# A change to a kernel

A Trainium2 kernel in raw Bass. Each change is traced through the code before it is run; then its result is given, and at the end why.

## The inputs

From the reference program:

~~~python
kernel_name = 'mk_adaln_d2_jaxref_r8_28c836'
~~~

The reference program's inputs, by name, type and shape:

~~~text
L0_attn_x: float32 [8, 256, 128]
L0_attn_w_qkv: float32 [384, 128]
L0_attn_w_gated: float32 [128, 128]
L0_attn_w_proj: float32 [128, 128]
L0_attn_gn_weight: float32 [128]
L0_attn_gn_bias: float32 [128]
L0_ffn_Wg: float32 [128, 8]
L0_ffn_W1: float32 [8, 128, 512]
L0_ffn_b1: float32 [8, 512]
L0_ffn_W2: float32 [8, 512, 128]
L0_ffn_b2: float32 [8, 128]
L0_c: float32 [8, 128]
L0_wmod: float32 [128, 768]
L1_attn_Wq: float32 [128, 128]
L1_attn_Wk: float32 [128, 128]
L1_attn_Wv: float32 [128, 128]
L1_attn_Wo: float32 [128, 128]
L1_ffn_router_w: float32 [8, 128]
L1_ffn_router_b: float32 [8]
L1_ffn_gate_w: float32 [8, 512, 128]
L1_ffn_up_w: float32 [8, 512, 128]
L1_ffn_down_w: float32 [8, 128, 512]
L1_c: float32 [8, 128]
L1_wmod: float32 [128, 768]
~~~

## The kernel

This version passes the check below. Parts that the changes do not touch are left out, as marked.

~~~python
from contextlib import ExitStack
from itertools import zip_longest
import numpy as np
import concourse.bass as bass
from concourse import mybir
F32 = mybir.dt.float32
BF16 = mybir.dt.bfloat16
I32 = mybir.dt.int32
U32 = mybir.dt.uint32
ALU = mybir.AluOpType
ACT = mybir.ActivationFunctionType
AX_X = mybir.AxisListType.X
P = 128
NB, T, C = 8, 256, 128
H, HD = 16, 8
E, F = 8, 512
TOK = NB * T
NT = TOK // P
KT = T // P
FK = F // P
CHOICES = 2
TILES = (CHOICES * TOK + E * (P - 1)) // P
RING = 4
EPS = 1e-5
FLOOR = 0.25
BIG = 3.0e38
PARTS = 3
HALF_ROWS = 64
MAX_ROW = 48
HH = H // 2
SLOTS = 12
MAX_LATE = 3
LAST_LOADS = 4
LANES = 4
STACKS = 4
TWO_ONES = float(np.array([0x3F803F80], np.uint32).view(np.float32)[0])
CONST_COLS = [("ident", P), ("causal", P), ("same_head", P),
# ... lines 38 to 43 left out
CONST_N = _o
D_MAJOR = np.arange(C).reshape(H, HD).T.reshape(-1)
# ... lines 46 to 79 left out
def rows_by_output(w):
    return w.reshape(2, 2, 4, HD, C).transpose(0, 2, 1, 3, 4).reshape(C, C)
def uses_of(r):
    return (TILES - r + RING - 1) // RING
LAYER0_TOTAL = {
    **dict.fromkeys(("x_t_ps", "h_t", "v_ps", "x_mid", "out_ps", "w_out", "o_t", "h_mul",
                     "h2_ps", "h2_t", "logits_ps", "logits", "qk_ps", "var", "rstd",
                     "mix3_", "mixed_x", "v_"), NB),
    **dict.fromkeys(("stats", "mv", "xh", "h_tok", "mix1_", "mixed"), 2 * NB),
# ... lines 89 to 105 left out
        for base in (name[:at], name[:at - 1]):
# ... lines 107 to 116 left out
def at_least(eng, sem, count, base=0):
    if count > 0:
        eng.wait_ge(sem, count + base)
def cnt(b):
    return max(0, min(b + 1, NB))
def adaln_layers(nc, ins, out):
    ctx = ExitStack()
    with ctx:
        def sb(name, shape, dt=F32):
            return ctx.enter_context(nc.sbuf_tensor(name, [P] + shape, dt))
        def dram(name, shape, dt=F32):
            return nc.dram_tensor(name, shape, dt, kind="Internal").ap()
        handle = Named(lambda name: ctx.enter_context(nc.semaphore(name)))
        sem = Named(lambda name: handle["%s%s" % split_layer(name)[::2]])
        base = Named(lambda name: LAYER0_TOTAL[split_layer(name)[0]] * split_layer(name)[1]
                     if split_layer(name)[0] in LAYER0_TOTAL else 0)
        X = sb("X", [NT, C])
# ... lines 134 to 171 left out
        V = sb("V", [2, KT, 8 * 48])
# ... lines 173 to 188 left out
        den_inv = sb("den_inv", [4, 8])
        logits = sb("logits", [E, NT])
        r_max = sb("r_max", [NT])
        r_min = sb("r_min", [NT])
# ... lines 193 to 265 left out
        bank = [ctx.enter_context(nc.psum_tensor(f"bank{i}", [P, 512], F32)) for i in range(4)]
        pair = [ctx.enter_context(nc.psum_tensor(f"pair{i}", [P, 1024], F32)) for i in range(2)]
        P0, P1, P2, Y0 = bank
        HIDDEN = P1[:, :], P2[:, :]
        UP = Y0[:, :], pair[0][:, 0:512]
        Y_ROWS = pair[0][:, 512:512 + C], pair[1][:, 0:C]
# ... lines 272 to 282 left out
        def is_diagonal(g):
            return g % 3 != 1
# ... lines 285 to 288 left out
        LAG = {0: dict(scores=1, back=2, route=3, last=4, logits=4), 1: dict(max_rows=2, mods=3, back=4, logits=5, last=5)}
        def stages(l, s):
            got = {"front": s, "next": s + 1} | {k: s - v for k, v in LAG[l].items()}
            return {k: (b if 0 <= b < NB else None) for k, b in got.items()}
        def group_at(s, g, lead):
            k = SLOTS * s + g - lead
            return divmod(k, SLOTS) if 0 <= k < NB * SLOTS else (None, None)
        EXP_LEAD = SLOTS + MAX_LATE + SLOTS + SLOTS // 2
        MAX_LEAD = SLOTS + MAX_LATE
        STEPS = {l: range(-1, NB + LAG[l]["last"]) for l in range(2)}
        @block.sync
        def _(sp):
# ... lines 301 to 382 left out
            for s in STEPS[1]:
                b = stages(1, s)
                if b["mods"] is not None:
                    load_mod(1, b["mods"])
                if b["logits"] is not None:
                    store_h(1, b["logits"])
                if b["front"] is not None:
                    store_parts(1, b["front"])
                    load_stacks(1, b["front"])
            load_gb(1)
            ov = out.rearrange("b (k p) c -> p b k c", p=P)
# ... lines 394 to 405 left out
        def _(pe):
# ... lines 407 to 429 left out
            def project_v(l, b, ps):
                for k in range(KT):
                    i = pe.matmul(ps[:, k * P:(k + 1) * P], h_t[:, b % 2, k * P:(k + 1) * P], w_v[:, :],
                                  start=True, stop=True)
                if l == 0:
                    i = pe.matmul(ps[:, T:2 * T], w_gate[:, :], h_t[:, b % 2], start=True, stop=True)
                i.then_inc(sem[f"v_ps{l}"], 1)
# ... lines 437 to 480 left out
            def average_heads(b):
# ... lines 482 to 484 left out
                pe.matmul(P2[:, 0:2], const("head_avg"), gn_mv[:, :], start=True, stop=True).then_inc(sem["gn_avg_ps"], 1)
            def project_out(l, b):
                pe.wait_ge(sem[f"o_t{l}"], base[f"o_t{l}"] + b + 1)
                pe.wait_ge(sem[f"w_out{l}"], base[f"w_out{l}"] + b + 1)
                for k in range(KT):
                    i = pe.matmul(P1[:, k * P:(k + 1) * P], o_t[:, b % 2, k * P:(k + 1) * P], w_out[:, b % 2, :],
                                  start=True, stop=True)
                i.then_inc(sem[f"out_ps{l}"], 1)
            def transpose_h2(l, b):
                pe.wait_ge(sem[f"h_tok{l}"], base[f"h_tok{l}"] + 2 * (b + 1))
                for k in range(KT):
                    i = pe.transpose(P0[:, k * P:(k + 1) * P], h_tok[:, b % 2, k], const("ident"))
                i.then_inc(sem[f"h2_ps{l}"], 1)
# ... lines 498 to 512 left out
            for s in STEPS[0]:
                b = stages(0, s)
                a, m, z, y = b["front"], b["scores"], b["back"], b["route"]
                if a is not None:
                    at_least(pe, sem["rot_a"], cnt(s - 1))
# ... lines 518 to 550 left out
                if z is not None:
                    at_least(pe, sem["rot_b"], cnt(s))
                    at_least(pe, sem["k_tok"], cnt(s - 1))
                    project_out(0, z)
                if m is not None:
                    retention_pv(m, 2)
# ... lines 557 to 582 left out
            def expert_tiles(l):
                def transpose_rows(n, r, uses):
                    pe.wait_ge(sem[f"gathered{r}_{l}"], base[f"gathered{r}_{l}"] + 16 * (uses + 1))
                    pe.transpose(P0[:, 0:P], x_rows[:, r, :], const("ident")).then_inc(sem[f"x_t_e_ps{l}"], 1)
                def first(n, r):
                    pe.wait_ge(sem[f"x_t{l}"], base[f"x_t{l}"] + n + 1)
                    pe.wait_ge(sem[f"w_now{l}"], base[f"w_now{l}"] + 2 * n + 2)
                    if l == 0:
                        at_least(pe, sem["act_hid0"], n - 1)
                    at_least(pe, sem[f"hid_t{l}"], n - 1, base[f"hid_t{l}"])
                    for which, (banks, done) in enumerate(((HIDDEN, f"hidden_ps{l}"), (UP, "up_ps"))[:l + 1]):
                        for k in range(FK):
                            at = banks if l == 1 or k < FK // 2 else UP
                            i = pe.matmul(at[r % 2][:, k * P:(k + 1) * P], w_now[:, r % 2, which, k * P:(k + 1) * P],
                                          x_t[:, r % 2, :], start=True, stop=True)
                        i.then_inc(sem[done], 1)
                def second(n, r):
                    at_least(pe, sem[f"y_rows{l}"], n - 1, base[f"y_rows{l}"])
                    pe.wait_ge(sem[f"w2_now{l}"], base[f"w2_now{l}"] + (n + 1) * (2 - l))
                    if l == 0:
                        pe.wait_ge(sem["act_hid0"], n + 1)
                    pe.wait_ge(sem[f"hid_t{l}"], base[f"hid_t{l}"] + n + 1)
                    for k in range(FK):
                        i = pe.matmul(Y_ROWS[r % 2], hid_t[:, r % 2, k * P:(k + 1) * P], w2_now[:, r % 2, k, :],
                                      start=(k == 0), stop=(k == FK - 1))
                    i.then_inc(sem[f"y_ps{l}"], 1)
                def step(n, r, uses):
                    first(n, r)
                    if exists(n + 1):
                        transpose_rows(n + 1, (r + 1) % RING, uses + (r + 1) // RING)
                    if exists(n - 1):
                        second(n - 1, (r - 1) % RING)
                transpose_rows(0, 0, 0)
                all_tiles(step)
                second(TILES - 1, (TILES - 1) % RING)
# ... lines 618 to 663 left out
                    at_least(pe, sem["softmax_y"], b - 1)
# ... lines 665 to 667 left out
                    out = 2 * t0 + a * P
                    i = pe.matmul(bank[32 * n:32 * n + 32, out:out + P], v_packed[b % 4][:, s0 // P, at:at + 32],
                                  probs[:, g % 4, n * P:(n + 1) * P], start=(g == 0), stop=(g == SLOTS - 1),
                                  skip_group_check=True)
                i.then_inc(sem["pv_1"], 1)
            def max_to_rows(b):
                pe.wait_ge(sem["max_parts"], 2 * (b + 1))
                for k in range(KT):
                    i = pe.transpose(P0[0:2 * H, k * 64:(k + 1) * 64].bitcast(BF16), max_parts[:, b % 2, k], ident_b[:, :])
                i.then_inc(sem["max_t_ps"], 1)
            def output_by_token(b):
                pe.wait_ge(sem["softmax_y"], b + 1)
                for k in range(4):
                    i = pe.transpose(P1[:, k * P:(k + 1) * P], y_keep[:, b % 2, k * P:(k + 1) * P], const("ident"))
                i.then_inc(sem["y_tok_ps"], 1)
            def output_by_channel(b):
                pe.wait_ge(sem["y_tok"], b + 1)
                for k in range(KT):
                    i = pe.transpose(P1[:, k * P:(k + 1) * P], y_tok[:, k, :], const("ident"))
                i.then_inc(sem["o_t_ps"], 1)
            for s in STEPS[1]:
                b = stages(1, s)
                a, mx, z, y = b["front"], b["max_rows"], b["back"], b["logits"]
                for g in range(SLOTS):
                    w, i = group_at(s, g, EXP_LEAD - 1)
                    m, j = group_at(s, g, MAX_LEAD - 1)
                    for _ in zip_longest(exp_scores(w, i) if w is not None else (), max_scores(m, j) if m is not None else ()):
                        pass
                    if m is not None:
                        max_mask(m, j)
                    w, i = group_at(s, g, EXP_LEAD + 2)
                    if w is not None:
                        softmax_pv(w, i)
                    if g == 0 and a is not None:
                        at_least(pe, sem["max_t"], cnt(s - 3))
                        at_least(pe, sem["logits1"], cnt(s - 6), base["logits1"])
                        transpose_x(1, a)
                    if g == 1 and a is not None:
                        project_qk(1, a)
                    if g == 1 and z is not None:
                        at_least(pe, sem["v_1"], cnt(s - 1), base["v_1"])
                        output_by_token(z)
                    if g == 4 and mx is not None:
                        at_least(pe, sem["part1_1"], cnt(s), base["part1_1"])
                        at_least(pe, sem["rest1_1"], cnt(s), base["rest1_1"])
                        at_least(pe, sem["logits1"], cnt(s - 6), base["logits1"])
                        max_to_rows(mx)
                    if g == 4 and z is not None:
                        output_by_channel(z)
                    if g == 6 and z is not None:
                        project_out(1, z)
                    if g == 7 and y is not None:
                        at_least(pe, sem["part1_1"], cnt(s), base["part1_1"])
                        at_least(pe, sem["rest1_1"], cnt(s), base["rest1_1"])
                        at_least(pe, sem["max_t"], cnt(s - 2))
                        at_least(pe, sem["logits1"], cnt(s - 6), base["logits1"])
                        transpose_h2(1, y)
                    if g == 8 and a is not None:
                        at_least(pe, sem["x_mid1"], cnt(s - 4), base["x_mid1"])
                        project_v(1, a, P1)
                    if g == 9 and y is not None:
                        route_logits(1, y)
            routing(1)
            expert_tiles(1)
        @block.vector
        def _(ve):
            def norm_stats(l, which, b):
                tag = f"{l}_{which}"
                for k in range(KT):
                    ve.bn_stats(stats[:, which, k], X[:, b * KT + k, :]).then_inc(sem[f"stats{tag}"], 1)
                ve.wait_ge(sem[f"stats{tag}"], base[f"stats{tag}"] + 2 * (b + 1))
                for k in range(KT):
                    ve.bn_aggr(mv[:, which, k], stats[:, which, k]).then_inc(sem[f"mv{tag}"], 1)
                ve.wait_ge(sem[f"mv{tag}"], base[f"mv{tag}"] + 2 * (b + 1))
                ve.tensor_scalar(var_eps[:, which, :], mv[:, which, :, 1], EPS, None, ALU.add).then_inc(sem[f"var{tag}"], 1)
            def norm_apply(l, which, b):
                tag = f"{l}_{which}"
                ve.wait_ge(sem[f"rstd{tag}"], base[f"rstd{tag}"] + b + 1)
                if which == 0:
                    at_least(ve, sem[f"x_t_ps{l}"], cnt(b - 2), base[f"x_t_ps{l}"])
                else:
                    at_least(ve, sem[f"h_mul{l}"], cnt(b - 2), base[f"h_mul{l}"])
                for k in range(KT):
                    ve.tensor_scalar(xh[:, which, b % 2, k], X[:, b * KT + k, :], mv[:, which, k, 0:1], rstd[:, which, k:k + 1],
                                     ALU.subtract, ALU.mult).then_inc(sem[f"xh{tag}"], 1)
            def read_logits(l, b):
                ve.wait_ge(sem[f"logits_ps{l}"], base[f"logits_ps{l}"] + b + 1)
                dst = logits[:, :, b * KT:(b + 1) * KT].rearrange("p e k -> p k e")
                src = (P2, P0)[l][:, 0:KT * E].rearrange("p (k e) -> p k e", e=E)
                if l == 0:
                    ve.tensor_copy(dst, src).then_inc(sem[f"logits{l}"], 1)
                else:
                    ve.tensor_tensor(dst, src, router_b[:, :].unsqueeze(1).broadcast_to((P, KT, E)), ALU.add)\
                      .then_inc(sem[f"logits{l}"], 1)
            def add_to_x(l, b):
                ve.wait_ge(sem[f"out_ps{l}"], base[f"out_ps{l}"] + b + 1)
                xs = X[:, b * KT:(b + 1) * KT, :]
                ve.tensor_tensor(xs, P1[:, 0:T].rearrange("p (k c) -> p k c", k=KT), xs, ALU.add)\
                  .then_inc(sem[f"x_mid{l}"], 1)
# ... lines 767 to 820 left out
            norm_stats(0, 0, 0)
            norm_apply(0, 0, 0)
            ve.wait_ge(sem["mod_t_ps"], 1)
            kinds = lambda t: t.rearrange("p l (n k) b -> p l n k b", k=3)
# ... lines 825 to 838 left out
            for s in STEPS[0]:
                b = stages(0, s)
                a, m, z, y = b["front"], b["scores"], b["back"], b["route"]
                if b["logits"] is not None:
                    read_logits(0, b["logits"])
                if z is not None:
                    group_stats(z)
                if m is not None:
                    mask_scores(m, 0)
                if y is not None:
                    norm_apply(0, 1, y)
                if m is not None:
                    mask_scores(m, 1)
# ... lines 852 to 855 left out
                if z is not None:
                    group_apply(z)
                n = b["next"]
                if n is not None and n > 0:
                    if n == 1:
# ... lines 861 to 865 left out
                if n is not None and n > 0:
                    norm_apply(0, 0, n)
                if m is not None:
                    mask_scores(m, 3)
# ... lines 870 to 874 left out
            def routing(l):
# ... lines 876 to 882 left out
                L = logits[:, :, :]
                ve.wait_ge(sem[f"logits{l}"], base[f"logits{l}"] + NB)
                if l == 0:
                    ve.wait_ge(sem["bf16_consts"], 5)
# ... lines 887 to 959 left out
            def expert_tiles(l):
                def copy_second(n, r):
                    e = ve.value_load(tile_exp[0:1, bass.ds(n, 1)], min_val=0, max_val=E - 1)
                    ve.tensor_copy(w2_now[:, r % 2], W2[:, bass.ds(e, 1), :, :].rearrange("p e k c -> p (e k) c"))\
                      .then_inc(sem[f"w2_now{l}"], 1)
                    if l == 0:
                        ve.tensor_copy(b2_now[:, r % 2, :], B2[:, bass.ds(e, 1), :]).then_inc(sem["w2_now0"], 1)
                def keep_rows(n, r, uses):
                    if l == 0:
                        ve.wait_ge(sem["w2_now0"], 2 * n + 2)
                    at_least(ve, sem[(f"tile_out{r}", f"scattered{r}_1")[l]], 16 * uses)
                    ve.wait_ge(sem[f"y_ps{l}"], base[f"y_ps{l}"] + n + 1)
                    if l == 0:
                        ve.tensor_tensor(y_rows[:, r, :], Y_ROWS[r % 2], b2_now[:, r % 2, :], ALU.add).then_inc(sem["y_rows0"], 1)
                    else:
                        ve.tensor_copy(y_rows[:, r, :], Y_ROWS[r % 2]).then_inc(sem["y_rows1"], 1)
                def step(n, r, uses):
                    at_least(ve, sem[f"y_ps{l}"], n - 1, base[f"y_ps{l}"])
                    if l == 0:
                        ve.wait_ge(sem["w_now0"], 2 * n + 2)
                        ve.wait_ge(sem["hidden_ps0"], n + 1)
                        for k in range(FK // 2):
                            i = ve.tensor_scalar(hid_t[:, r % 2, k * P:(k + 1) * P], HIDDEN[r % 2][:, k * P:(k + 1) * P],
                                                 b_now[:, r, k:k + 1], 0.0, ALU.add, ALU.max)
                        i.then_inc(sem["hid_t0"], 1)
                    else:
                        ve.wait_ge(sem["act_hid1"], base["act_hid1"] + n + 1)
                        ve.wait_ge(sem["up_ps"], n + 1)
                        ve.tensor_tensor(hid_t[:, r % 2, :], UP[r % 2], hid_g[:, r % 2, :], ALU.mult).then_inc(sem["hid_t1"], 1)
                    if exists(n - 1):
                        keep_rows(n - 1, (r - 1) % RING, uses - (r == 0))
                    if l == 0:
                        at_least(ve, sem["y_rows0"], n)
                    if exists(n + 1):
                        copy_second(n + 1, r + 1)
                ve.wait_ge(sem[f"tile_exp{l}"], base[f"tile_exp{l}"] + 1)
                ve.wait_ge(sem[f"experts{l}_in"], 16 * (2 * E + 2 * (l == 0)))
                copy_second(0, 0)
                all_tiles(step)
                keep_rows(TILES - 1, (TILES - 1) % RING, (TILES - 1) // RING)
            def mix(l, b):
                for k in range(KT):
                    ve.wait_ge(sem[f"mix1_{l}"], base[f"mix1_{l}"] + 2 * b + k + 1)
                    at_least(ve, sem[f"mix3_{l}"], b, base[f"mix3_{l}"])
                    ve.scalar_tensor_tensor(out=y_mix2[:, k, :], in0=y_pair[:, b % 2, 1, k],
                                            scalar=weight[:, 1, b * KT + k:b * KT + k + 1], in1=y_mix[:, k, :],
                                            op0=ALU.mult, op1=ALU.add).then_inc(sem[f"mixed{l}"], 1)
            def mix_into_x(l, b):
                ve.wait_ge(sem[f"mix3_{l}"], base[f"mix3_{l}"] + b + 1)
                xs = X[:, b * KT:(b + 1) * KT, :]
                ve.tensor_tensor(xs, xs, y_mix3[:, :, :], ALU.add).then_inc(sem[f"mixed_x{l}"], 1)
            routing(0)
            expert_tiles(0)
            def max_of(b, g):
                ve.wait_ge(sem["scores_max"], SLOTS * b + g + 1)
                if g == 0:
                    at_least(ve, sem["max_parts"], 2 * b)
                ps = pair[0][:, (g % 2) * 512:(g % 2 + 1) * 512]
                a, i = divmod(g, SLOTS // 2)
                if i < 2:
                    ve.tensor_reduce(row_max[:, 0, HH * a + 4 * i:HH * a + 4 * i + 4], ps.rearrange("p (h s) -> p h s", h=4),
                                     AX_X, ALU.max).then_inc(sem["maxed"], 1)
                else:
                    at = HH * a + 2 * (i - 2)
                    ve.tensor_reduce(row_max[:, 1, at:at + 2], ps.rearrange("p (h s) -> p h s", h=2), AX_X, ALU.max)\
                      .then_inc(sem["maxed"], 1)
            def split_max(b):
                ve.wait_ge(sem["maxed"], SLOTS * (b + 1))
                at_least(ve, sem["max_t_ps"], cnt(b - 2))
                hi, lo = (max_parts[:, b % 2].rearrange("p k (h r) -> p r k h", r=2)[:, r] for r in range(2))
                ve.tensor_scalar(hi, row_max[:, :, :], -1.0, None, ALU.mult).then_inc(sem["max_hi"], 1)
                ve.wait_ge(sem["max_hi"], b + 1)
                ve.scalar_tensor_tensor(out=lo, in0=row_max[:, :, :], scalar=-1.0, in1=hi, op0=ALU.mult, op1=ALU.subtract)\
                  .then_inc(sem["max_parts"], 2)
            def rest_of_qk(b):
                ve.wait_ge(sem["part1_1"], base["part1_1"] + b + 1)
                at_least(ve, sem["part3_1"], cnt(b - 2), base["part3_1"])
                ve.tensor_tensor(rest[:, b % 2, :], P0[:, :], parts[:, b % 2, 0, :], ALU.subtract).then_inc(sem["rest1_1"], 1)
            def divide(b):
                ve.wait_ge(sem["y_tok_ps"], b + 1)
                by_head = P1[:, :].rearrange("p (r x) -> p r x", x=16)
                ve.reciprocal(den_inv[:, :, :].rearrange("p k r -> p (k r)"), by_head[:, :, HD]).then_inc(sem["den_inv"], 1)
                ve.wait_ge(sem["den_inv"], b + 1)
                at_least(ve, sem["o_t_ps"], b)
                ve.tensor_tensor(y_tok[:, :, :].rearrange("p k c -> p (k c)").rearrange("p (r x) -> p r x", x=HD), by_head[:, :, 0:HD],
                                 den_inv[:, :, :].rearrange("p k r -> p (k r)").unsqueeze(2).broadcast_to((P, 32, HD)), ALU.mult)\
                  .then_inc(sem["y_tok"], 1)
            for s in STEPS[1]:
                b = stages(1, s)
                a, z, y, n = b["front"], b["back"], b["logits"], b["next"]
                if s == -1:
                    mix(0, 0)
                    mix_into_x(0, 0)
                    ve.wait_ge(sem["mixed_x0"], 1)
                    norm_stats(1, 0, 0)
                    mix(0, 1)
                    norm_apply(1, 0, 0)
                    mix_into_x(0, 1)
                for g in range(SLOTS):
                    m, i = group_at(s, g, MAX_LEAD)
                    if m is not None:
                        max_of(m, i)
                        if i == SLOTS - 1:
                            split_max(m)
                    if g == 0 and n is not None and n > 0:
                        ve.wait_ge(sem["mixed_x0"], n + 1)
                        norm_stats(1, 0, n)
                    if g == 2 and a is not None:
                        rest_of_qk(a)
                    if g == 2 and z is not None:
                        divide(z)
                    if g == 5 and n is not None and n > 0:
                        norm_apply(1, 0, n)
                    if g == 9 and 0 <= s and s + 2 < NB:
                        mix(0, s + 2)
                    if g == 7 and z is not None:
                        add_to_x(1, z)
                        ve.wait_ge(sem["x_mid1"], base["x_mid1"] + z + 1)
                        norm_stats(1, 1, z)
                    if g == 9 and z is not None:
                        norm_apply(1, 1, z)
                    if g == 10 and y is not None:
                        read_logits(1, y)
                    if g == 11 and 0 <= s and s + 2 < NB:
                        mix_into_x(0, s + 2)
            routing(1)
            expert_tiles(1)
            for b in range(NB + 2):
                if b < NB:
                    for k in range(KT):
                        i = b * KT + k
                        ve.wait_ge(sem["mix1_1"], base["mix1_1"] + i + 1)
                        ve.scalar_tensor_tensor(out=last_mix2[:, i, :], in0=last_pair[:, 1, i, :], scalar=weight[:, 1, i:i + 1],
                                                in1=last_mix1[:, i, :], op0=ALU.mult, op1=ALU.add).then_inc(sem["mixed1"], 1)
                if b >= 2:
                    xs = slice((b - 2) * KT, (b - 1) * KT)
                    ve.wait_ge(sem["mix3_1"], base["mix3_1"] + b - 1)
                    ve.tensor_tensor(X[:, xs, :], X[:, xs, :], last_mix3[:, xs, :], ALU.add).then_inc(sem["mixed_x1"], 1)
        @block.scalar
        def _(act):
            def modulate(l, b):
                act.wait_ge(sem[f"x_t_ps{l}"], base[f"x_t_ps{l}"] + b + 1)
                at_least(act, sem[f"v_ps{l}"], cnt(b - 2), base[f"v_ps{l}"])
                if b == 0 and l == 0:
                    act.wait_ge(sem["mod_t"], 8)
                act.activation(h_t[:, b % 2], P0[:, 0:T], ACT.Identity, bias=mod_t[:, l, 0, b:b + 1],
                               scale=mod_t[:, l, 1, b:b + 1]).then_inc(sem[f"h_t{l}"], 1)
            def split_heads(b):
                act.wait_ge(sem["qk0"], b + 1)
                at_least(act, sem["scores0"], 4 * cnt(b - 2))
                for j in range(4):
                    i = act.activation(q_heads[b % 2][:, j, :], qk[:, b % 3, 0:T], ACT.Copy, scale=const("quad")[:, j:j + 1])
                i.then_inc(sem["q_heads"], 1)
            def first_part(l, b):
                at_least(act, sem[f"parts_out{l}_{b % 2}"], 16 * (b // 2), base[f"parts_out{l}_{b % 2}"])
                act.wait_ge(sem["qk_ps1"], base["qk_ps1"] + b + 1)
                act.copy(parts[:, b % 2, 0, :], P0[:, :]).then_inc(sem["part1_1"], 1)
            def second_part(l, b):
                act.wait_ge(sem[f"rest1_{l}"], base[f"rest1_{l}"] + b + 1)
                act.copy(parts[:, b % 2, 1, :], rest[:, b % 2, :]).then_inc(sem[f"part2_{l}"], 1)
            def keep_h2(l, b):
                act.wait_ge(sem[f"h2_ps{l}"], base[f"h2_ps{l}"] + b + 1)
                at_least(act, sem[f"logits_ps{l}"], b, base[f"logits_ps{l}"])
                act.copy(h2_t[:, :], P0[:, 0:T]).then_inc(sem[f"h2_t{l}"], 1)
            for l in range(2):
                act.dma_start(c_t[:, l, :], ins[f"c_t{l}"]).then_inc(sem["c_in"], 16)
# ... lines 1126 to 1135 left out
            for s in STEPS[0]:
                b = stages(0, s)
                a, m, z, y = b["front"], b["scores"], b["back"], b["route"]
                if a is not None:
                    modulate(0, a)
# ... lines 1141 to 1176 left out
            def expert_tiles(l):
                def keep_x_t(n, r):
                    act.wait_ge(sem[f"x_t_e_ps{l}"], base[f"x_t_e_ps{l}"] + n + 1)
                    act.copy(x_t[:, r % 2, :], P0[:, 0:P]).then_inc(sem[f"x_t{l}"], 1)
                def copy_first(n, r, e):
                    if l == 0:
                        act.copy(b_now[:, r, :], B1[:, bass.ds(e, 1), :].rearrange("p e k -> p (e k)")).then_inc(sem["w_now0"], 1)
                        act.copy(w_now[:, r % 2, 0, :], W1[:, bass.ds(e, 1), :].rearrange("p e f -> p (e f)"))\
                           .then_inc(sem["w_now0"], 1)
                    else:
                        act.copy(w_now[:, r % 2, 0, :], W1[:, bass.ds(e, 1), :].rearrange("p e f -> p (e f)"))\
                           .then_inc(sem["w_now1"], 1)
                        act.copy(w_now[:, r % 2, 1, :], W_up[:, bass.ds(e, 1), :].rearrange("p e f -> p (e f)"))\
                           .then_inc(sem["w_now1"], 1)
                def expert_of(n):
                    return act.value_load(tile_exp[0:1, bass.ds(n, 1)], min_val=0, max_val=E - 1)
                def step(n, r, uses):
                    e = expert_of(n + 2) if exists(n + 2) else None
                    if l == 0:
                        act.wait_ge(sem["w_now0"], 2 * n + 2)
                        act.wait_ge(sem["hidden_ps0"], n + 1)
                        at_least(act, sem["y_ps0"], n - 1)
                        for k in range(FK // 2, FK):
                            i = act.activation(hid_t[:, r % 2, k * P:(k + 1) * P], UP[r % 2][:, k * P:(k + 1) * P],
                                               ACT.Relu, bias=b_now[:, r, k:k + 1])
                        i.then_inc(sem["act_hid0"], 1)
                    else:
                        at_least(act, sem["hid_t1"], n - 1, base["hid_t1"])
                        act.wait_ge(sem["hidden_ps1"], base["hidden_ps1"] + n + 1)
                        act.activation(hid_g[:, r % 2, :], HIDDEN[r % 2], ACT.Silu).then_inc(sem["act_hid1"], 1)
                    if exists(n + 1):
                        keep_x_t(n + 1, r + 1)
                    if exists(n + 2):
                        copy_first(n + 2, (r + 2) % RING, e)
                act.wait_ge(sem[f"tile_exp{l}"], base[f"tile_exp{l}"] + 1)
                act.wait_ge(sem[f"experts{l}_in"], 16 * (2 * E + 2 * (l == 0)))
                if l == 1:
                    act.wait_ge(sem["up_in"], 16 * E)
                for n in range(2):
                    copy_first(n, n, expert_of(n))
                    if n == 0:
                        keep_x_t(0, 0)
                all_tiles(step)
            def gap_exp_of(l):
                act.wait_ge(sem[f"gap{l}"], base[f"gap{l}"] + 1)
                act.activation(gap_exp[:, :], gap[:, :], ACT.Exp).then_inc(sem[f"gap_exp{l}"], 1)
            def mix1(l, b):
                act.wait_ge(sem[f"pair_in{l}_{b % 2}"], base[f"pair_in{l}_{b % 2}"] + 64 * (b // 2 + 1))
                act.wait_ge(sem[f"weights{l}"], base[f"weights{l}"] + 1)
                for k in range(KT):
                    at_least(act, sem[f"mixed{l}"], 2 * (b - 1) + k + 1, base[f"mixed{l}"])
                    act.activation(y_mix[:, k, :], y_pair[:, b % 2, 0, k], ACT.Copy, scale=weight[:, 0, b * KT + k:b * KT + k + 1])\
                       .then_inc(sem[f"mix1_{l}"], 1)
            act.wait_ge(sem["scores0"], 4 * NB)
            b2 = ins["b2"].rearrange("(a e) c -> a (e c)", a=1)
            act.dma_start(B2[:, :, :].rearrange("p e c -> p (e c)"), b2.broadcast_to((P, E * C))).then_inc(sem["experts0_in"], 16)
            gap_exp_of(0)
            expert_tiles(0)
            act.wait_ge(sem["y_ps0"], TILES)
            act.wait_ge(sem["w_now0"], 2 * TILES)
            act.wait_ge(sem["w2_now0"], 2 * TILES)
            for s in STEPS[1]:
                b = stages(1, s)
                a, z, mx, y = b["front"], b["back"], b["max_rows"], b["logits"]
                def keep_v():
                    act.wait_ge(sem["v_ps1"], base["v_ps1"] + a + 1)
                    if a == 0:
                        act.wait_ge(sem["v_ones"], 8)
                    at_least(act, sem["pv_1"], SLOTS * cnt(a - 4), base["pv_1"])
                    to = v_packed[a % 4].rearrange("p k (q x) -> p (k q) x", q=8)
                    got = P1[:, 0:T].rearrange("p (k a j n d) -> p (k a) n j d", k=KT, a=2, j=2, n=4)
                    for j in range(2):
                        i = act.copy(to[:, :, 32 * j:32 * j + HD].rearrange("p (m n) d -> p m n d", n=4), got[:, :, :, j])
                    i.then_inc(sem["v_1"], 1)
                def stack_max(b):
                    act.wait_ge(sem["max_t"], b + 1)
                    at_least(act, sem["scores_exp"], SLOTS * cnt(b - STACKS))
                    for a in range(2):
                        rows = slice(a * HALF_ROWS + MAX_ROW, (a + 1) * HALF_ROWS)
                        act.dma_start(q_half[rows, b % STACKS, :].rearrange("p (h t) -> p h t", h=HH),
                                     max_t[a * H:(a + 1) * H, b % 2, :].unsqueeze(1).broadcast_to((H, HH, T)))\
                          .then_inc(sem[f"max_in{b % 2}"], 16)
                if s == -1:
                    mix1(0, 0)
                    mix1(0, 1)
                if 0 <= s - 1 < E:
                    load_expert(1, s - 1)
                for g in range(SLOTS):
                    w, i = group_at(s, g, EXP_LEAD)
                    if w is not None:
                        act.wait_ge(sem["scores_exp"], SLOTS * w + i + 1)
                        at_least(act, sem["pv_1"], SLOTS * w + i - 3, base["pv_1"])
                        act.activation(probs[:, i % 4, :], half_bank(i), ACT.Exp, scale=float(HD) ** -0.5)\
                           .then_inc(sem["exped"], 1)
                    if g == 0 and a is not None:
                        modulate(1, a)
                    if g == 0 and z is not None:
                        act.wait_ge(sem["pv_1"], base["pv_1"] + SLOTS * (z + 1))
                        at_least(act, sem["y_tok_ps"], cnt(z - 2))
                        act.copy(y_keep[:, z % 2, :], (Y0, P2)[z % 2][:, :]).then_inc(sem["softmax_y"], 1)
                    if g == 2 and a is not None:
                        first_part(1, a)
                    if g == 3 and a is not None:
                        second_part(1, a)
                    if g == 4 and mx is not None:
                        act.wait_ge(sem["max_t_ps"], mx + 1)
                        at_least(act, sem[f"max_in{mx % 2}"], 32 * (mx // 2))
                        act.copy(max_t[0:2 * H, mx % 2, :], P0[0:2 * H, 0:P].bitcast(BF16)).then_inc(sem["max_t"], 1)
                    if g == 5 and mx is not None:
                        stack_max(mx)
                    if g == 5 and z is not None:
                        act.wait_ge(sem["o_t_ps"], z + 1)
                        at_least(act, sem["out_ps1"], cnt(z - 2), base["out_ps1"])
                        act.copy(o_t[:, z % 2, :], P1[:, 0:T]).then_inc(sem["o_t1"], 1)
                    if g == 7 and 0 <= s and s + 2 < NB:
                        mix1(0, s + 2)
                    if g == 8 and y is not None:
                        keep_h2(1, y)
                    if g == 9 and a is not None:
                        keep_v()
            gap_exp_of(1)
            expert_tiles(1)
            act.wait_ge(sem["weights1"], base["weights1"] + 1)
            for i in range(NT):
                if i % (NT // LAST_LOADS) == 0:
                    act.wait_ge(sem[f"last_in{i // (NT // LAST_LOADS)}"], 32)
                act.activation(last_mix1[:, i, :], last_pair[:, 0, i, :], ACT.Copy, scale=weight[:, 0, i:i + 1])\
                   .then_inc(sem["mix1_1"], 1)
        @block.gpsimd
        def _(gp):
            def inverse_root(l, which, b):
                gp.wait_ge(sem[f"var{l}_{which}"], base[f"var{l}_{which}"] + b + 1)
                gp.tensor_tensor(rstd[:, which, :], var_eps[:, which, :], half_neg[:, :], ALU.pow)\
                  .then_inc(sem[f"rstd{l}_{which}"], 1)
            def modulate_rows(l, b):
                gp.wait_ge(sem[f"xh{l}_1"], base[f"xh{l}_1"] + 2 * (b + 1))
                gp.wait_ge(sem[f"mod_bc{b % 4}_{l}"], base[f"mod_bc{b % 4}_{l}"] + 16 * (b // 4 + 1))
                wide = lambda k: mod_bc[:, b % 4, k * C:(k + 1) * C].unsqueeze(1).broadcast_to((P, KT, C))
                at_least(gp, sem[f"h_stored{l}_{b % 2}"], 16 * (b // 2), base[f"h_stored{l}_{b % 2}"])
                at_least(gp, sem[f"h2_ps{l}"], cnt(b - 2), base[f"h2_ps{l}"])
                gp.tensor_tensor(h_tmp[:, :, :], xh[:, 1, b % 2], wide(2), ALU.mult).then_inc(sem[f"h_mul{l}"], 1)
                gp.wait_ge(sem[f"h_mul{l}"], base[f"h_mul{l}"] + b + 1)
                gp.tensor_tensor(h_tok[:, b % 2], h_tmp[:, :, :], wide(1), ALU.add).then_inc(sem[f"h_tok{l}"], 2)
            def scale_w_out(l, b):
                if b == 0 and l == 0:
                    gp.wait_ge(sem["late_in"], 16 * 5)
                if b == 0 and l == 1:
                    gp.wait_ge(sem["w1_in"], 48)
                gp.wait_ge(sem[f"mod_bc{b % 4}_{l}"], base[f"mod_bc{b % 4}_{l}"] + 16 * (b // 4 + 1))
                at_least(gp, sem[f"out_ps{l}"], cnt(b - 2), base[f"out_ps{l}"])
                gp.tensor_tensor(w_out[:, b % 2, :], w_proj[:, :], mod_bc[:, b % 4, 0:C], ALU.mult).then_inc(sem[f"w_out{l}"], 1)
            def third_part(l, b):
                gp.wait_ge(sem[f"part2_{l}"], base[f"part2_{l}"] + b + 1)
                gp.tensor_tensor(parts[:, b % 2, 2, :], rest[:, b % 2, :], parts[:, b % 2, 1, :], ALU.subtract)\
                  .then_inc(sem[f"part3_{l}"], 1)
            gp.wait_ge(sem["first_memsets"], 3)
            inverse_root(0, 0, 0)
            for r in range(4):
                gp.memset(v_wide[r][:, :, :], 0.0).then_inc(sem["v_clear"], 1)
            gp.memset(ones_b[:, :], 1.0).then_inc(sem["bf16_consts"], 1)
            gp.wait_ge(sem["consts_in"], 16)
            for dst, name in ((before_b, "before"), (iota_b, "iota"), (ident_b, "ident"), (tile_id_b, "tile_id")):
# ... lines 1339 to 1343 left out
            for s in STEPS[0]:
                b = stages(0, s)
                a, m, z, y, n = b["front"], b["scores"], b["back"], b["route"], b["next"]
                if z is not None:
                    scale_w_out(0, z)
# ... lines 1349 to 1360 left out
                if n is not None and n > 0:
                    inverse_root(0, 0, n)
                if y is not None:
                    modulate_rows(0, y)
                if z is not None:
                    inverse_root(0, 1, z)
            def expert_tiles(l):
                def gather(n):
                    at_least(gp, sem[f"x_t_e_ps{l}"], n - RING + 1, base[f"x_t_e_ps{l}"])
                    gp.indirect_dma_start(out=x_rows[:, n % RING, :], out_offset=None, in_=h_d[l],
                                          in_offset=bass.IndirectOffsetOnAxis(ap=src_row[:, n:n + 1], axis=0))\
                      .then_inc(sem[f"gathered{n % RING}_{l}"], 16)
                def scatter(n):
                    gp.wait_ge(sem[f"y_rows{l}"], base[f"y_rows{l}"] + n + 1)
                    gp.indirect_dma_start(out=ye_d[l], out_offset=bass.IndirectOffsetOnAxis(ap=dst_row[:, n:n + 1], axis=0),
                                          in_=y_rows[:, n % RING, :], in_offset=None)\
                      .then_inc(sem[f"scattered{n % RING}_{l}"], 16)
                gp.wait_ge(sem[f"gap{l}"], base[f"gap{l}"] + 4)
                gp.tensor_tensor(hot_vals[:, :, 1, :], hot_tile[:, :, :],
                                 tile_id_b[:, :].unsqueeze(2).broadcast_to((P, CHOICES * NT, TILES)), ALU.mult)\
                  .then_inc(sem[f"hot_vals{l}"], 1)
                gp.wait_ge(sem[f"src_row{l}"], base[f"src_row{l}"] + 1)
                for r in range(2):
                    gp.wait_ge(sem[f"h_stored{l}_{r}"], base[f"h_stored{l}_{r}"] + 16 * (NB // 2))
                for n in range(RING):
                    gather(n)
                if l == 1:
                    gp.wait_ge(sem["dst_row1"], base["dst_row1"] + 1)
                for n in range(TILES):
                    if n + RING < TILES:
                        gather(n + RING)
                    if l == 1:
                        scatter(n)
                if l == 0:
                    gp.wait_ge(sem["y_rows0"], TILES)
            def gather_pair(b, i):
                a, k = i // KT, i % KT
                if b == 0 and i == 0:
                    for r in range(RING):
                        gp.wait_ge(sem[f"tile_out{r}"], 16 * uses_of(r))
                at_least(gp, sem["mixed0"], 2 * cnt(b - 2))
                gp.indirect_dma_start(out=y_pair[:, b % 2, a, k], out_offset=None, in_=ye_d[0],
                                      in_offset=bass.IndirectOffsetOnAxis(
                                          ap=slot_i[:, a * NT + b * KT + k:a * NT + b * KT + k + 1], axis=0))\
                  .then_inc(sem[f"pair_in0_{b % 2}"], 16)
            def mix3(l, b):
                if b == 0:
                    gp.wait_ge(sem[f"gb_bc{l}"], base[f"gb_bc{l}"] + 16)
                gp.wait_ge(sem[f"mixed{l}"], base[f"mixed{l}"] + 2 * (b + 1))
                at_least(gp, sem[f"mixed_x{l}"], b, base[f"mixed_x{l}"])
                gp.tensor_tensor(y_mix3[:, :, :], y_mix2[:, :, :], gb_bc[:, b, :].unsqueeze(1).broadcast_to((P, KT, C)),
                                 ALU.mult).then_inc(sem[f"mix3_{l}"], 1)
            expert_tiles(0)
            for r in range(4):
                gp.memset(v_packed[r][:, :, :], 1.0).then_inc(sem["v_ones"], 1)
            gp.wait_ge(sem["v_ones"], 4)
            for r in range(4):
                gp.memset(v_packed[r].rearrange("p k (q x) -> p (k q) x", q=8)[:, :, 16:32], 0.0).then_inc(sem["v_ones"], 1)
            for s in STEPS[1]:
                b = stages(1, s)
                a, z, n = b["front"], b["back"], b["next"]
                if s == -1:
                    for c in range(2):
                        for i in range(CHOICES * KT):
                            gather_pair(c, i)
                    mix3(0, 0)
                    inverse_root(1, 0, 0)
                    mix3(0, 1)
                for g in range(SLOTS):
                    w, i = group_at(s, g, EXP_LEAD)
                    if w is not None and is_diagonal(i):
                        gp.wait_ge(sem["exped"], SLOTS * w + i + 1)
                        cells = probs[:, i % 4, :].rearrange("p (n t) -> p n t", t=P)
                        gp.affine_select(out=cells, in_=cells, compare_op=ALU.is_ge, fill=0.0, base=0,
                                         pattern=[[0, 4], [1, P]], channel_multiplier=-1)\
                          .then_inc(sem["probs_causal"], 1)
                    if g in (0, 1, 3, 5) and 0 <= s and s + 2 < NB:
                        gather_pair(s + 2, (0, 1, 3, 5).index(g))
                    if g == 1 and n is not None and n > 0:
                        inverse_root(1, 0, n)
                    if g == 2 and z is not None:
                        scale_w_out(1, z)
                    if g == 4 and a is not None:
                        third_part(1, a)
                    if g == 10 and 0 <= s and s + 2 < NB:
                        mix3(0, s + 2)
                    if g == 7 and z is not None:
                        inverse_root(1, 1, z)
                    if g == 10 and z is not None:
                        modulate_rows(1, z)
            expert_tiles(1)
            gp.wait_ge(sem["gb_bc1"], base["gb_bc1"] + 16)
            for b in range(NB):
                rows = slice(b * KT, (b + 1) * KT)
                gp.wait_ge(sem["mixed1"], base["mixed1"] + 2 * (b + 1))
                gp.tensor_tensor(last_mix3[:, rows, :], last_mix2[:, rows, :],
                                 gb_bc[:, b, :].unsqueeze(1).broadcast_to((P, KT, C)), ALU.mult).then_inc(sem["mix3_1"], 1)
def kernel(**inputs):
    import concourse.bacc as bacc
    from concourse.bass_utils import run_bass_kernel_spmd
    a = {k: np.asarray(v) for k, v in inputs.items()}
    pair_swap = np.arange(C) ^ 1
    w_qkv = a["L0_attn_w_qkv"]
    q_w, k_w, v_w = w_qkv[0:C], w_qkv[C:2 * C], w_qkv[2 * C:]
    order = D_MAJOR
    consts, rotary = shape_constants()
    arrays = {
        "x": a["L0_attn_x"],
        "consts": consts, "rotary": rotary,
        "c_t0": a["L0_c"].T, "c_t1": a["L1_c"].T,
        "wmod0": a["L0_wmod"], "wmod1": a["L1_wmod"],
        "w_qk0": np.concatenate([q_w.T, k_w.T], 1),
        "w_qks": np.concatenate([q_w[pair_swap].T, k_w[pair_swap].T], 1),
        "w_v0": v_w.T,
        "w_gate": a["L0_attn_w_gated"].T,
        "w_proj0": a["L0_attn_w_proj"].T,
        "gn": np.stack([a["L0_attn_gn_weight"], a["L0_attn_gn_bias"]], 1),
        "router_w0": a["L0_ffn_Wg"],
        "w1": a["L0_ffn_W1"], "b1": a["L0_ffn_b1"].reshape(E, FK, P).transpose(2, 0, 1), "w2": a["L0_ffn_W2"], "b2": a["L0_ffn_b2"],
        "w_qk1": np.concatenate([a["L1_attn_Wq"][order].T, a["L1_attn_Wk"][order].T], 1),
        "w_v1": a["L1_attn_Wv"].T,
        "w_proj1": rows_by_output(a["L1_attn_Wo"].T),
        "router_w1": a["L1_ffn_router_w"].T, "router_b": a["L1_ffn_router_b"],
        "gate_w": a["L1_ffn_gate_w"].transpose(0, 2, 1),
        "up_w": a["L1_ffn_up_w"].transpose(0, 2, 1),
        "down_w": a["L1_ffn_down_w"].transpose(0, 2, 1),
    }
    arrays = {k: np.ascontiguousarray(v) for k, v in arrays.items()}
    nc = bacc.Bacc("TRN2", target_bir_lowering=False, num_devices=1)
    ins = {k: nc.dram_tensor(f"in_{k}", v.shape, mybir.dt.from_np(v.dtype), kind="ExternalInput").ap()
           for k, v in arrays.items()}
    out = nc.dram_tensor("out_x", (NB, T, C), F32, kind="ExternalOutput").ap()
# ... lines 1493 to 1496 left out
~~~

## The check

Each version is built for the chip and then run in the instruction-level simulator with its race detector on. The run must end, and the outputs must be finite and agree with the reference within bounds. A version can fail by a data race, a semaphore race, a deadlock, NaN or inf, wrong values, a read of memory that it has not written, or a refusal by the build. The simulator fills memory that was never written with NaN and refuses most reads of bytes that still belong to an earlier tile.

## Change 1, to the kernel above

~~~diff
--- before.py
+++ after.py
@@ -712,17 +712,17 @@
                         at_least(pe, sem["rest1_1"], cnt(s), base["rest1_1"])
                         at_least(pe, sem["logits1"], cnt(s - 6), base["logits1"])
                         max_to_rows(mx)
-                    if g == 4 and z is not None:
+                    if g == 5 and z is not None:
                         output_by_channel(z)
-                    if g == 6 and z is not None:
-                        project_out(1, z)
                     if g == 7 and y is not None:
                         at_least(pe, sem["part1_1"], cnt(s), base["part1_1"])
                         at_least(pe, sem["rest1_1"], cnt(s), base["rest1_1"])
                         at_least(pe, sem["max_t"], cnt(s - 2))
                         at_least(pe, sem["logits1"], cnt(s - 6), base["logits1"])
                         transpose_h2(1, y)
-                    if g == 8 and a is not None:
+                    if g == 7 and z is not None:
+                        project_out(1, z)
+                    if g == 9 and a is not None:
                         at_least(pe, sem["x_mid1"], cnt(s - 4), base["x_mid1"])
                         project_v(1, a, P1)
                     if g == 9 and y is not None:
@@ -1052,36 +1052,34 @@
                     mix_into_x(0, 0)
                     ve.wait_ge(sem["mixed_x0"], 1)
                     norm_stats(1, 0, 0)
-                    mix(0, 1)
                     norm_apply(1, 0, 0)
-                    mix_into_x(0, 1)
                 for g in range(SLOTS):
                     m, i = group_at(s, g, MAX_LEAD)
                     if m is not None:
                         max_of(m, i)
                         if i == SLOTS - 1:
                             split_max(m)
-                    if g == 0 and n is not None and n > 0:
+                    if g == 2 and a is not None:
+                        rest_of_qk(a)
+                    if g == 3 and z is not None:
+                        divide(z)
+                    if g == 4 and n is not None and n > 0:
+                        mix(0, n)
+                    if g == 6 and n is not None and n > 0:
+                        mix_into_x(0, n)
+                    if g == 7 and n is not None and n > 0:
                         ve.wait_ge(sem["mixed_x0"], n + 1)
                         norm_stats(1, 0, n)
-                    if g == 2 and a is not None:
-                        rest_of_qk(a)
-                    if g == 2 and z is not None:
-                        divide(z)
-                    if g == 5 and n is not None and n > 0:
-                        norm_apply(1, 0, n)
-                    if g == 9 and 0 <= s and s + 2 < NB:
-                        mix(0, s + 2)
-                    if g == 7 and z is not None:
+                    if g == 8 and z is not None:
                         add_to_x(1, z)
                         ve.wait_ge(sem["x_mid1"], base["x_mid1"] + z + 1)
                         norm_stats(1, 1, z)
-                    if g == 9 and z is not None:
+                    if g == 9 and n is not None and n > 0:
+                        norm_apply(1, 0, n)
+                    if g == 10 and z is not None:
                         norm_apply(1, 1, z)
                     if g == 10 and y is not None:
                         read_logits(1, y)
-                    if g == 11 and 0 <= s and s + 2 < NB:
-                        mix_into_x(0, s + 2)
             routing(1)
             expert_tiles(1)
             for b in range(NB + 2):
@@ -1237,7 +1235,7 @@
             act.wait_ge(sem["w2_now0"], 2 * TILES)
             for s in STEPS[1]:
                 b = stages(1, s)
-                a, z, mx, y = b["front"], b["back"], b["max_rows"], b["logits"]
+                a, z, mx, y, n = b["front"], b["back"], b["max_rows"], b["logits"], b["next"]
                 def keep_v():
                     act.wait_ge(sem["v_ps1"], base["v_ps1"] + a + 1)
                     if a == 0:
@@ -1258,7 +1256,6 @@
                           .then_inc(sem[f"max_in{b % 2}"], 16)
                 if s == -1:
                     mix1(0, 0)
-                    mix1(0, 1)
                 if 0 <= s - 1 < E:
                     load_expert(1, s - 1)
                 for g in range(SLOTS):
@@ -1284,15 +1281,15 @@
                         act.copy(max_t[0:2 * H, mx % 2, :], P0[0:2 * H, 0:P].bitcast(BF16)).then_inc(sem["max_t"], 1)
                     if g == 5 and mx is not None:
                         stack_max(mx)
-                    if g == 5 and z is not None:
+                    if g == 6 and z is not None:
                         act.wait_ge(sem["o_t_ps"], z + 1)
                         at_least(act, sem["out_ps1"], cnt(z - 2), base["out_ps1"])
                         act.copy(o_t[:, z % 2, :], P1[:, 0:T]).then_inc(sem["o_t1"], 1)
-                    if g == 7 and 0 <= s and s + 2 < NB:
-                        mix1(0, s + 2)
+                    if g == 1 and n is not None and n > 0:
+                        mix1(0, n)
                     if g == 8 and y is not None:
                         keep_h2(1, y)
-                    if g == 9 and a is not None:
+                    if g == 10 and a is not None:
                         keep_v()
             gap_exp_of(1)
             expert_tiles(1)
@@ -1425,7 +1422,6 @@
                             gather_pair(c, i)
                     mix3(0, 0)
                     inverse_root(1, 0, 0)
-                    mix3(0, 1)
                 for g in range(SLOTS):
                     w, i = group_at(s, g, EXP_LEAD)
                     if w is not None and is_diagonal(i):
@@ -1434,19 +1430,19 @@
                         gp.affine_select(out=cells, in_=cells, compare_op=ALU.is_ge, fill=0.0, base=0,
                                          pattern=[[0, 4], [1, P]], channel_multiplier=-1)\
                           .then_inc(sem["probs_causal"], 1)
-                    if g in (0, 1, 3, 5) and 0 <= s and s + 2 < NB:
-                        gather_pair(s + 2, (0, 1, 3, 5).index(g))
-                    if g == 1 and n is not None and n > 0:
-                        inverse_root(1, 0, n)
                     if g == 2 and z is not None:
                         scale_w_out(1, z)
                     if g == 4 and a is not None:
                         third_part(1, a)
-                    if g == 10 and 0 <= s and s + 2 < NB:
-                        mix3(0, s + 2)
-                    if g == 7 and z is not None:
+                    if g == 5 and n is not None and n > 0:
+                        mix3(0, n)
+                    if g in (6, 7, 9, 10) and 0 <= s and s + 2 < NB:
+                        gather_pair(s + 2, (6, 7, 9, 10).index(g))
+                    if g == 8 and n is not None and n > 0:
+                        inverse_root(1, 0, n)
+                    if g == 8 and z is not None:
                         inverse_root(1, 1, z)
-                    if g == 10 and z is not None:
+                    if g == 11 and z is not None:
                         modulate_rows(1, z)
             expert_tiles(1)
             gp.wait_ge(sem["gb_bc1"], base["gb_bc1"] + 16)
~~~

### Trace

1. Diff by hunk.
 - PE: `output_by_channel(z)` moves g4→g5, `project_out(1, z)` g6→g7 (after `transpose_h2`), `project_v(1, a, P1)` g8→g9. Touches P1, `o_t_ps`, `out_ps1`, `v_ps1`.
 - VE: at s=-1 `mix(0, 1)` and `mix_into_x(0, 1)` go. `divide` moves g2→g3. `mix(0, n)` is at g4, `mix_into_x(0, n)` at g6, `norm_stats(1, 0, n)` at g7, `add_to_x` and `norm_stats(1, 1, z)` at g8, `norm_apply(1, 0, n)` at g9, `norm_apply(1, 1, z)` at g10. Touches X, y_mix2, y_mix3, xh, mv, P1.
 - ACT: `n` is bound; `mix1(0, 1)` at s=-1 goes; `mix1(0, n)` is at g1; the `o_t` copy moves g5→g6, `keep_v` g9→g10.
 - GpSimd: `mix3(0, 1)` at s=-1 goes; `mix3(0, n)` is at g5; gathers move to g6, 7, 9, 10; `inverse_root(1, 0, n)` and `inverse_root(1, 1, z)` are at g8; `modulate_rows` moves g10→g11.

2. Counts. STEPS[1] runs s=-1..12. `n` = s+1 is at least 1 for s=0..6, so mix1, mix, mix3 and mix_into_x run for batch 0 at s=-1 and for batches 1..7 afterwards: NB batches each, as LAYER0_TOTAL holds with NB for `mix3_` and `mixed_x` and 2 * NB for `mix1_` and `mixed`, which rise twice a batch. Gathers cover 0 and 1 at s=-1 and 2..7 for s=0..5. All bases stay right.

3. y_pair slots. At s=0 the gather of batch 2 writes slot 0. `at_least(gp, sem["mixed0"], 2 * cnt(b - 2))` asks for 2, met by `mix(0, 0)`. At s=5 batch 7 asks for 12, which is `mix(0, 5)` at s=4. ACT's wait for `pair_in0_0` at 64*(b//2+1) cannot be met by a later batch's increments, since batch b+2 is gathered only after `mixed0` of b, which follows mix1(b). Neither a slot race nor a semaphore race is present there.

4. y_mix, y_mix2, y_mix3 are single buffers. mix1(0,1) waits for `mixed0` at 1 and 2; mix(0,1) for `mix3_0` at 1; mix3(0,1) for `mixed0` at 4 and `mixed_x0` at 1; mix_into_x(0,1) for `mix3_0` at 2. Each reuse is covered. Then `ve.wait_ge(sem["mixed_x0"], n + 1)` precedes norm_stats at g7, so the VE read after write on X is ordered too.

5. Does the new interleave deadlock? In a middle step s=5: VE g4 needs ACT g1; VE g6 needs GpSimd g5, which needs ACT's exp at g5, which needs PE's scores from g4. PE g5 needs `y_tok` from VE g3; ACT g6 needs PE g5; PE g7 needs ACT g6 and `w_out` from GpSimd g2; VE g8 needs PE g7; GpSimd g8 needs VE g8; VE g9 needs GpSimd g8; PE g9 needs VE g8. GpSimd g11 needs VE g10. Every printed edge points to an earlier or equal group with the producer placed first. `max_scores` and `exp_scores` are left out; no printed edge closes a cycle.

6. P1 while `a` exists. output_by_token, divide (`y_tok_ps`), output_by_channel, ACT copy (`o_t_ps`), project_out (waits `o_t1`), add_to_x (waits `out_ps1`), then project_v with `at_least(pe, sem["x_mid1"], cnt(s - 4), ...)`: at s=5 this asks for 2, exactly z=1. keep_v follows, and the next output_by_token waits for `v_1` at cnt(s-1). The chain is full for s≤7. At s=8 the front batch is gone, but P1's last read is keep_v(7), and `v_1` at 8 covers it.

7. P1 for s≥9: project_v no longer runs, so its `x_mid1` wait is gone, and `v_1` stands at cnt=8 already. What then orders output_by_token(z), a full write of P1, after `add_to_x(1, z-1)`, a VE read of `P1[:, 0:T]`? The remaining named wait is `softmax_y`, from an ACT copy that waits on `pv_1` and `y_tok_ps` only. An indirect path through GpSimd exists: inverse_root(1,1,z-1) waits for `var1_1`, which VE produces after add_to_x; a later affine_select on GpSimd raises `probs_causal`, which PV must wait for before it uses masked probs (softmax_pv is partly left out, but its masked data can come no other way).

8. At s=9, z=5: at step 8 GpSimd does inverse_root(1,1,4) at g8, then affine_select k=12*8+9-33=72 at g9 (i=0, diagonal). PE runs PV slot 72 at step 8, g11 (96+11-35=72), before step 9 g1. Ordered. At s=10, z=6: inverse_root(5) is at step 9 g8, affine slot 84 at g9, PE PV slot 84 at step 9 g11. Ordered.

9. At s=11, z=7: the last slot is 95. GpSimd reaches it at step 10 with 120+g-33=95, so g=8; i=11, 11%3=2, diagonal. Within g8 the affine_select block stands before `inverse_root(1, 1, z)`. So slot 95's `probs_causal` is issued before GpSimd waits for `var1_1` of batch 6, and g9 gives k=96, None. In the old code inverse_root(1,1,6) stood at g7, before slot 95 at g8, and PE's PV slot 95 (step 10 g10) inherited the order. That path is cut.

10. Is there another path to PE by step 11 g1? Max slots ended: VE's last max_of is at step 9 g2. `transpose_h2(1, 5)` at step 10 g7 waits for `h_tok` of batch 5 (step 9 g11) and `logits1` at cnt(4), read at step 9 g10; both precede add_to_x(6). ACT at step 10 waits on PE items only (`scores_exp`, `pv_1`, `y_tok_ps`, `o_t_ps`, `out_ps1`, `h2_ps`, `logits_ps1`). route_logits(1, 5) is partly left out; its natural wait is `h2_t1`, not x_mid of batch 6. `h_tok` of batch 6 is waited for only at step 11 g7. Step 11 g1 has PV k=97, None, and no front.

11. So after project_out(1, 6) PE may finish PV slots 92..95, ACT may copy y_keep, and output_by_token(7) may write P1 while VE's add_to_x(1, 6) still reads it. The Trainium skill says engines run independently and synchronize only through semaphores, and that a TensorE write against a VectorE read of one bank and quadrant is a collision. This is an unordered pair over the same bytes.

12. Other moves: `o_t` copy waits for `out_ps1` at cnt(z-2); keep_v waits for `pv_1` of a-4, finished at step s-1 g10; xh half 1 waits for `h_mul1`. These close. P0 keeps its waits: `part1_1` and `rest1_1` at cnt(s), `max_t` at cnt(s-2), `logits1` at cnt(s-6).

13. Weighing: no deadlock, count or value fault is seen. The forecast is a data race on P1 between PE's output_by_token(7) at step 11 and VE's add_to_x(1, 6), since inverse_root moved behind the last affine_select. Doubt remains in the unseen waits of route_logits and softmax_pv.

Verdict before the run: it fails with a data race (chance of passing: 14 in 100).

### Result

The version failed with a data race.

~~~text
PsumBankConflict: PSUM bank conflict (core 0): PE WRITE(bank1) and the earlier DVE READ(bank1) both use PSUM bank 1, partitions 0-31, and nothing orders them: the earlier instruction is DVE instruction #774 and engine PE is only synchronized with DVE instructions through #773.
Prior Instruction I-7029 : DVE TensorTensor wait:S[out_ps]>=15 out=[dt.float32@X_set+1536:[[2048, 128], [1, 256]]] in=[dt.float32@bank1_set:[[512, 128], [1, 256]], dt.float32@X_set+1536:[[2048, 128], [1, 256]]] op=AluOpType.add  update:S[x_mid]++1
Current Instruction I-3696 :  PE Matmult wait:S[softmax_y]>=8 out=[dt.float32@bank1_set:[[512, 128], [1, 128]]] in=[dt.float32@consts_set:[[1124, 128], [1, 128]], dt.float32@y_pad_set+512:[[2048, 128], [1, 128]]] start_tensor_calc=True stop_tensor_calc=True is_transpose=True tile_size=(128, 128) tile_position=(0, 0) 
~~~

## Trying a fix

Step 11 already found this pair. The DVE read waiting for `out_ps` at 15 is `add_to_x(1, 6)`, base 8 plus 7; the PE write waiting for `softmax_y` at 8 is `output_by_token(7)`, both on P1. The repair makes PE wait for batch z-1's `x_mid1`, leaving every moved line in place.

~~~diff
--- before.py
+++ after.py
@@ -707,4 +707,5 @@
                     if g == 1 and z is not None:
                         at_least(pe, sem["v_1"], cnt(s - 1), base["v_1"])
+                        at_least(pe, sem["x_mid1"], cnt(z - 1), base["x_mid1"])
                         output_by_token(z)
                     if g == 4 and mx is not None:
~~~

For z=7 the new wait asks for 8 + 7 = 15, which `add_to_x(1, 6)` raises after its read. That read needs only `project_out(1, 6)`, one step earlier on PE, so no cycle appears. The next increment follows `project_out(1, z)`, after the wait, so it cannot race. No count or space changes. PE's steps before 11 ran past the detector; the remaining doubt is a hidden fault in the tail or a left-out line. Chance of passing: 90 in 100.

The patched version passed the check.

The run confirms the forecast: the added wait orders the pair, no second fault appears, and the moved lines pass with it; the patched version was not run on a chip. The patch cures the fault, keeps the change whole and gives up only the overlap of `output_by_token(z)` with `add_to_x(1, z - 1)`.

## Why change 1 failed

From s=8 `project_v` and its `x_mid1` wait no longer run, and from s=9 the wait for `v_1` at 8 asks for nothing new. In the passing kernel `inverse_root(1, 1, 6)` stood at g7, before the last diagonal slot, so that slot's signal carried the order to PE. The change puts it at g8, behind that slot's `affine_select`. PE's wait for `probs_causal` is in left-out lines, so this path is inferred; that the pair has no order after the change is what the message reports.

The deciding rule is the check's: two engines' uses of one bank on the same partitions need an order between them. The Trainium skill's PSUM page says a TensorE write and a VectorE read in one bank and quadrant at the same time are a hardware error and can give wrong data, so a chip is exposed too. Whether the timing would meet was not run.

The trace in hindsight. The cause was reached: steps 9 and 11 decided it.

Step 11 has one false count: "after project_out(1, 6) PE may finish PV slots 92..95". At step 10 g7 `softmax_pv` stands before `project_out`, and 120+7−35=92, so only 93 to 95 follow. Step 10 has another: "Step 11 g1 has PV k=97" should be 132+1−35=98, which is still None, so the conclusion stands.

Step 10 rested on unseen waits of `route_logits`, and steps 7 and 8 on unseen waits of `softmax_pv`; the message settles that none of them orders this pair. That `softmax_pv` orders the pairs of step 8 stays inferred, though the detector let those pairs pass. The patched version differs from the failing one by the `x_mid1` wait alone and passes, which also settles, in the simulator, the doubts about deadlock, counts and the other moves.

To carry over. When work is reordered inside a pipelined loop, check the drain steps, where guarded stages and their waits stop running. Find which other engine's chain carried the order for each reused buffer or PSUM bank, and recount whether the moved instruction still precedes that chain's last signal.
